# A change to a kernel

A Trainium2 kernel in raw Bass. Each change is traced through the code before it is run; then its result is given, and at the end why.

## The inputs

From the reference program:

~~~python
kernel_name = 'mk_hybrid_d1_jaxref_r8_acf71f'
_drawn_inputs = setup_inputs
def setup_inputs(seed: int=0):
    np.random.seed(seed)
    _w = jnp.asarray
    def _L0_attn_a_setup():
        import jax, jax.numpy as jnp
        import numpy as np
        import math
        D_MODEL = 128
        NUM_HEADS = 16
        key = jax.random.key(seed)
        k1, k2, k3 = jax.random.split(key, 3)
        B, S = (2, 256)
        x = jax.random.normal(k1, (B, S, D_MODEL), dtype=jnp.float32)
        W_kqv = jax.random.normal(k2, (D_MODEL, 3 * D_MODEL), dtype=jnp.float32) * (1.0 / math.sqrt(D_MODEL))
        m = jax.random.normal(k3, (NUM_HEADS, 1, 1), dtype=jnp.float32)
        return {'x': x, 'W_kqv': W_kqv, 'm': m}
    _L0_attn_a_in = _L0_attn_a_setup()
    def _L0_attn_b_setup():
        import jax, jax.numpy as jnp
        import numpy as np
        B, S, D, K = (4, 512, 128, 64)
        key = jax.random.key(seed)
        kx, kq, kk, kv, ko = jax.random.split(key, 5)
        scale = 1.0 / np.sqrt(D)
        return {'x': jax.random.normal(kx, (B, S, D), dtype=jnp.float32), 'Wq': jax.random.uniform(kq, (K, D), dtype=jnp.float32, minval=-scale, maxval=scale), 'Wk': jax.random.uniform(kk, (K, D), dtype=jnp.float32, minval=-scale, maxval=scale), 'Wv': jax.random.uniform(kv, (K, D), dtype=jnp.float32, minval=-scale, maxval=scale), 'Wo': jax.random.uniform(ko, (D, K), dtype=jnp.float32, minval=-1.0 / np.sqrt(K), maxval=1.0 / np.sqrt(K))}
    _L0_attn_b_in = _L0_attn_b_setup()
    def _L0_ffn_setup():
        import jax, jax.numpy as jnp
        import numpy as np
        D_MODEL = 128
        HIDDEN = 512
        NUM_EXPERTS = 8
        TOP_K = 2
        DEPTH = 12
        DEPTH_SCALE = 1.0 / np.sqrt(DEPTH)
        key = jax.random.key(seed)
        k_x, k_r, k_g, k_u, k_d = jax.random.split(key, 5)
        s_in = 1.0 / np.sqrt(D_MODEL)
        s_hid = 1.0 / np.sqrt(HIDDEN)
        return {'x': jax.random.normal(k_x, (2, 256, D_MODEL), dtype=jnp.float32), 'Wr': jax.random.normal(k_r, (D_MODEL, NUM_EXPERTS), dtype=jnp.float32) * s_in, 'Wg': jax.random.normal(k_g, (NUM_EXPERTS, D_MODEL, HIDDEN), dtype=jnp.float32) * s_in, 'Wu': jax.random.normal(k_u, (NUM_EXPERTS, D_MODEL, HIDDEN), dtype=jnp.float32) * s_in, 'Wd': jax.random.normal(k_d, (NUM_EXPERTS, HIDDEN, D_MODEL), dtype=jnp.float32) * s_hid}
    _L0_ffn_in = _L0_ffn_setup()
    _d = {'L0_attn_a_x': _L0_attn_a_in['x'], 'L0_attn_a_W_kqv': _L0_attn_a_in['W_kqv'], 'L0_attn_a_m': _L0_attn_a_in['m'], 'L0_attn_b_Wq': _L0_attn_b_in['Wq'], 'L0_attn_b_Wk': _L0_attn_b_in['Wk'], 'L0_attn_b_Wv': _L0_attn_b_in['Wv'], 'L0_attn_b_Wo': _L0_attn_b_in['Wo'], 'L0_ffn_Wr': _L0_ffn_in['Wr'], 'L0_ffn_Wg': _L0_ffn_in['Wg'], 'L0_ffn_Wu': _L0_ffn_in['Wu'], 'L0_ffn_Wd': _L0_ffn_in['Wd']}
    _x0 = _d['L0_attn_a_x']
    _d['L0_attn_a_x'] = jax.random.normal(jax.random.fold_in(jax.random.key(seed), 1), (4, 512, 128), dtype=_x0.dtype)
    del _x0
    return _d
def setup_inputs(seed=0):
    import zlib
    import numpy as np
    out = dict(_drawn_inputs(seed))
    spreads = {}
    factors = {}
    for name, (base, spread) in spreads.items():
        noise = np.random.default_rng([zlib.crc32(name.encode()), seed]).standard_normal(out[name].shape)
        drawn = base * np.exp(spread * noise) if base else spread * noise
        out[name] = jnp.asarray(drawn.astype(out[name].dtype))
    for name, factor in factors.items():
        out[name] = (out[name] * factor).astype(out[name].dtype)
    return out
~~~

## The kernel

This version passes the check below. Parts that the changes do not touch are left out, as marked.

~~~python
import concourse.bass as bass
from concourse import mybir
from contextlib import ExitStack
B, S, D = 4, 512, 128
P = 128
T = B * S // P
BT = S // P
H, HD = 16, 8
HG, GH = 4, 4
U = B * HG
E, HID = 8, 512
NJ = HID // P
K2 = 64
N_SLOT_TILES = (2 * B * S + E * (P - 1)) // P
ROW = D + E
NPART = 3
KROWS = 96
PROD0 = KROWS - NPART * NPART * HD
MROWS = KROWS + NPART
UC = GH * S
NEG = -1.0e30
EPS = 1e-5
SEG = [0, S, S + 384, S + 384 + 256]
PCOLS = 1280
MBANKS = [(0, 4, 0), (0, 2, 1), (2, 2, 1)] + [(a, 1, 2) for a in range(4)] + [(a, 1, 3) for a in range(4)]
NM = len(MBANKS)
XGROUPS = [(0, 2, 1, 0), (2, 2, 1, 0), (0, 2, 1, 1), (2, 2, 1, 1), (0, 4, 2, 2), (0, 4, 4, 3)]
NX = len(XGROUPS)
GROUPS_OF_KB = [2, 4, 5, 6]
def build(nc, x, wqk, wv, slopes, wq2, wk2, wv2, wo2, wr, wg, wu, wd, consts, pos_in, out):
    f32, bf16, i32 = mybir.dt.float32, mybir.dt.bfloat16, mybir.dt.int32
    ALU, ACT, AX = mybir.AluOpType, mybir.ActivationFunctionType, mybir.AxisListType
    ds = bass.ds
    ctx = ExitStack()
    with ctx:
        def sb(name, shape, dt=f32):
            return ctx.enter_context(nc.sbuf_tensor(name, shape, dt))
        def sem(name):
            return ctx.enter_context(nc.semaphore(name))
        def dram(name, shape, dt=f32):
            return nc.dram_tensor(name, shape, dt, kind="Internal").ap()
# ... lines 42 to 46 left out
        X = sb("X", [P, T, D])
        XW = sb("XW", [P, T, ROW])
        XNT = sb("XNT", [P, T * P])
        CON = sb("CON", [P, consts.shape[1]])
# ... lines 51 to 75 left out
        WQK = sb("WQK", [P, 2 * D])
        WV = sb("WV", [P, D])
# ... lines 78 to 81 left out
        WR = sb("WR", [P, E])
        WE = sb("WE", [P, 3, E * HID])
        WGU = WE[:, 0:2].rearrange("p i n -> p (i n)")
        WD = WE[:, 2]
        V = sb("V", [P, T, D])
        SCR = sb("SCR", [P, 5 * 4096], bf16)
        early = WE.rearrange("p k n -> p (k n)")
        BIAS = early[0:H, 0:5 * S].bitcast(bf16).rearrange("p (r t) -> p r t", r=10)
        POS = early[0:H, 5 * S:7 * S]
        QKR = [early[:, (7 + 2 * i) * S:(9 + 2 * i) * S].rearrange("p (a n) -> p a n", a=2) for i in range(2)]
        QKP = [early[:, (11 + 3 * g) * S:(14 + 3 * g) * S].bitcast(bf16).rearrange("p (c a n) -> p c a n", c=NPART, a=2)
# ... lines 93 to 97 left out
        QA = [sb(f"QA{i}", [MROWS, UC], bf16) for i in range(HG)]
        KA = [sb(f"KA{i}", [MROWS, UC], bf16) for i in range(HG)]
        PT = [SCR[:, 10240 * i:10240 * (i + 1)].bitcast(f32).rearrange("p (a n) -> p a n", a=GH)
              for i in range(2)]
        VU = [sb(f"VU{i}", [P, BT, GH, 32]) for i in range(2)]
# ... lines 103 to 108 left out
        OT = sb("OT", [P, S])
        rden = sb("rden", [P, BT, GH])
        NRM = [sb(f"NRM{i}", [P, BT, GH, HD]) for i in range(2)]
        PS = ctx.enter_context(nc.psum_tensor("PS", [P, 8, 512], f32))
        ld_x = [sem(f"ld_x{g}") for g in range(B)]
        ld_const, ld_wqkv, ld_small, ld_experts = sem("ld_const"), sem("ld_wqkv"), sem("ld_small"), sem("ld_experts")
        dve_chain, pool_chain, act_chain = sem("dve_chain"), sem("pool_chain"), sem("act_chain")
        ln_var, ln_centred, ln_std, ln_inverse = sem("ln_var"), sem("ln_centred"), sem("ln_std"), sem("ln_inverse")
        ln_done, ln_transposed, xnt_ready = sem("ln_done"), sem("ln_transposed"), sem("xnt_ready")
        consts_cast = sem("consts_cast")
        wq_scaled, k_ones, qk_proj, v_proj, v_copied = (
            sem("wq_scaled"), sem("k_ones"), sem("qk_proj"), sem("v_proj"), sem("v_copied"))
        part1, rest1, part2, part3 = sem("part1"), sem("rest1"), sem("part2"), sem("part3")
        parts_stored = [sem(f"parts_stored{g}") for g in range(B)]
        slopes_spread = sem("slopes_spread")
        bias_built, bias_stored, bias_loaded, slope_split = (
            sem("bias_built"), sem("bias_stored"), sem("bias_loaded"), sem("slope_split"))
        eps_ready = sem("eps_ready")
        vu_cleared = sem("vu_cleared")
        qk_loaded = [sem(f"qk_loaded{i}") for i in range(HG)]
        max_ready, max_used, st_ready, exp_done = (
            sem("max_ready"), sem("max_used"), sem("st_ready"), sem("exp_done"))
        cmax_transposed, negc_ready, cparts_ready, crows_loaded = (
            sem("cmax_transposed"), sem("negc_ready"), sem("cparts_ready"), [sem("crows_loaded0"), sem("crows_loaded1")])
        vu_ready, pv_done, ot_ready, to_ready, normed, x_added = (
            sem("vu_ready"), sem("pv_done"), sem("ot_ready"), sem("to_ready"), sem("normed"), sem("x_added"))
        std, rstd = stat[:, 0, :], stat[:, 1, :]
        def ln_stats(dve, link, LN, g):
            gs = slice(BT * g, BT * g + BT)
            for t in range(BT * g, BT * g + BT):
                last = nc.vector.bn_stats(half_stat[:, t, :], X[:, t, :])
            link(last)
            for t in range(BT * g, BT * g + BT):
                last = nc.vector.bn_aggr(mean_var[:, t, :], half_stat[:, t, :])
            last.then_inc(ln_var, 1)
            dve.wait_ge(ln_var, 4 * LN + g + 1)
            nc.vector.tensor_tensor(XW[:, gs, 0:D], X[:, gs, :], mean_var[:, gs, 0:1].to_broadcast([P, BT, D]),
                                    ALU.subtract).then_inc(ln_centred, 1)
        def ln_scale(dve, link, LN, g):
            gs = slice(BT * g, BT * g + BT)
            dve.wait_ge(ln_std, 4 * LN + g + 1)
            link(nc.vector.reciprocal(rstd[:, gs], std[:, gs]))
            dve.wait_ge(ln_centred, 4 * LN + g + 1)
            nc.vector.tensor_tensor(XW[:, gs, 0:D], XW[:, gs, 0:D], rstd[:, gs].unsqueeze(2).to_broadcast([P, BT, D]),
                                    ALU.mult).then_inc(ln_done, 1)
        def la_pool(pool):
            for g in range(2):
                gs = slice(BT * g, BT * g + BT)
                pool.wait_ge(ln_inverse, g + 1)
                pool.wait_ge(ln_centred, 12 + g + 1)
                nc.gpsimd.tensor_tensor(XW[:, gs, 0:D], XW[:, gs, 0:D],
                                        rstd[:, gs].unsqueeze(2).to_broadcast([P, BT, D]), ALU.mult).then_inc(ln_done, 1)
        def ln_scalar_std(act, LN, g):
            gs = slice(BT * g, BT * g + BT)
            act.wait_ge(ln_var, 4 * LN + g + 1)
            nc.scalar.activation(std[:, gs], mean_var[:, gs, 1], ACT.Sqrt, bias=eps[:, 0:1]).then_inc(ln_std, 1)
        def ln_scalar_copy(act, LN, g):
            act.wait_ge(ln_transposed, 4 * LN + g + 1)
            nc.scalar.activation(XNT[:, S * g:S * g + S], PS[:, g % 2, :], ACT.Copy).then_inc(xnt_ready, 1)
        def ln_tensor(pe, LN, g):
            pe.wait_ge(ln_done, 4 * LN + g + 1)
            if g >= 2:
                pe.wait_ge(xnt_ready, 4 * LN + g - 1)
            for t in range(BT):
                last = nc.tensor.transpose(PS[:, g % 2, P * t:P * t + P], XW[:, BT * g + t, 0:D], ident)
            last.then_inc(ln_transposed, 1)
# ... lines 175 to 177 left out
        OHS = sb("OHS", [P, T, E], bf16)[:, :, :]
# ... lines 179 to 182 left out
        OHLO = SCR[:, 0:4096].rearrange("p (c n) -> p c n", n=P)
        RHS = SCR[:, 4096:4096 + 6 * T * N_SLOT_TILES].rearrange("p (c k n) -> p c k n", c=2 * T, k=3)
# ... lines 185 to 196 left out
        G = [sb(f"G{i}", [P, ROW]) for i in range(4)]
# ... lines 198 to 206 left out
        def ffn_sems(f):
            names = ("onehots oh_tile oh_place xn_stored gath0 gath1 gath2 gath3 gcopied xT xt w gate up silu "
                     "h down wsel y scat0 scat1 carried y_loaded0 y_loaded1 y_loaded2 y_loaded3 out_sum pair_sum")
            return {**{n: sem(f"f{f}_{n}") for n in names.split()}, **ROUTE_SEMS}
        ROUTE_SEMS = {n: sem(n) for n in ("logits", "exp_arg", "pair_exp", "w1", "comb", "ohs", "totals", "prefix",
                                          "tokens", "gidx", "idx", "toff")}
        FS = [ffn_sems(0), ffn_sems(1)]
        DEPTH_SCALE = 12.0 ** -0.5
        NCH = 4
        def route_vector(dve, link, f):
            s = FS[f]
            m1, m2, k1, k2, dlt, w1, w2, ew = (rt[:, i, :] for i in range(8))
            def bt(a):
                return a.unsqueeze(2).to_broadcast([P, T, E])
            def be(a):
                return a.unsqueeze(1).to_broadcast([P, T, E])
            dve.wait_ge(s["logits"], f + 1)
            nc.vector.memset(y_free[:, :], 0.0).then_inc(s["y"], 1)
            LOG = PS[:, 2, 0:T * E].rearrange("p (t e) -> p t e", e=E)
# ... lines 226 to 231 left out
            link(nc.vector.reduce_max(m2, T1, AX.X))
            nc.vector.tensor_tensor(dlt, m2, m1, ALU.subtract).then_inc(s["exp_arg"], 1)
            link(nc.vector.tensor_tensor(T0, T1, bt(m2), ALU.is_ge))
            link(nc.vector.tensor_tensor(T0, T0, be(rev), ALU.mult))
# ... lines 236 to 256 left out
            C = 2 * T // NCH
# ... lines 258 to 283 left out
        def route_pool(pool, link, f):
# ... lines 285 to 292 left out
            C = 2 * T // NCH
# ... lines 294 to 299 left out
        def ffn_tensor(pe, f):
# ... lines 301 to 335 left out
            def transpose_x(q, rnd, n):
                pe.wait_ge(gath[q], 16 * (rnd + 1))
                if not isinstance(n, int) or n:
                    pe.wait_ge(s["xt"], n)
                nc.tensor.transpose(PS[:, 0, 0:P], G[q][:, 0:D], ident).then_inc(s["xT"], 1)
            def gate(par, n):
                pe.wait_ge(s["xt"], n + 1)
                pe.wait_ge(s["w"], n + 1)
                if not isinstance(n, int) or n:
                    pe.wait_ge(s["silu"], n)
                for j in range(NJ):
                    last = nc.tensor.matmul(PS[:, 1 + par, P * j:P * j + P], wcur[par][:, P * j:P * j + P],
                                            xt[par][:, :], start=True, stop=True)
                last.then_inc(s["gate"], 1)
            def up(par, n):
                if not isinstance(n, int) or n:
                    pe.wait_ge(s["h"], n)
                for j in range(NJ):
                    last = nc.tensor.matmul(PS[:, 3 + par, P * j:P * j + P], wcur[par][:, HID + P * j:HID + P * j + P],
                                            xt[par][:, :], start=True, stop=True)
                last.then_inc(s["up"], 1)
            def down(par, n, off):
                pe.wait_ge(s["h"], n + 1)
                pe.wait_ge(s["y"], n + 1)
                for j in range(NJ):
                    last = nc.tensor.matmul(PS[:, 6, 0:D], hs[par][:, P * j:P * j + P], WD[:, ds(off + P * j, P)],
                                            start=(j == 0), stop=(j == NJ - 1))
                last.then_inc(s["down"], 1)
            def tiles(r, left=None):
                for q in range(4 if left is None else left):
                    n, par, nxt = r * 4 + q, q % 2, (q + 1) % 2
                    if left is None or q + 1 < left:
                        gate(nxt, n + 1)
                    off = pe.value_load(te_off[0:1, ds(n, 1)], min_val=0, max_val=HID * (E - 1))
                    if left is None or q + 2 < left:
                        transpose_x((q + 2) % 4, r + (q + 2) // 4, n + 2)
                    if left is None or q + 1 < left:
                        up(nxt, n + 1)
                    down(par, n, off)
# ... lines 375 to 381 left out
        def ffn_scalar_route(act, f):
            s = FS[f]
            act.wait_ge(s["exp_arg"], f + 1)
            nc.scalar.activation(rt[:, 7, :], rt[:, 4, :], ACT.Exp).then_inc(s["pair_exp"], 1)
            C = 2 * T // NCH
            for c in range(NCH):
                cs = slice(C * c, C * c + C)
                act.wait_ge(s["onehots"], 2 * c + 1)
                nc.scalar.activation(RHS[:, cs, 2, :], RHS[:, cs, 0, :], ACT.Copy,
                                     scale=pcol if c < NCH // 2 else pcol2).then_inc(s["oh_place"], 1)
        def load_table(function):
            nc.scalar.activation(table_out[:, :], table_in[:, :], function)
        def ffn_scalar(act, f):
            s = FS[f]
            def xt_copy(par, n):
                act.wait_ge(s["xT"], n + 1)
                nc.scalar.activation(xt[par][:, :], PS[:, 0, 0:P], ACT.Copy).then_inc(s["xt"], 1)
            def weights(par, n):
                off = act.value_load(te_off2[0:1, ds(n, 1)], min_val=0, max_val=2 * HID * (E - 1))
                if not isinstance(n, int) or n >= 2:
                    act.wait_ge(s["up"], n - 1)
                nc.scalar.activation(wcur[par][:, :], WGU[:, ds(off, 2 * HID)], ACT.Copy).then_inc(s["w"], 1)
            def silu(par, n):
                act.wait_ge(s["gate"], n + 1)
                if not isinstance(n, int) or n >= 2:
                    act.wait_ge(s["down"], n - 1)
                nc.scalar.activation(hs[par][:, :], PS[:, 1 + par, :], ACT.Silu).then_inc(s["silu"], 1)
            def tiles(r, left=None):
                for q in range(2 if left is None else left):
                    n = r * 2 + q
                    if left is None or q + 2 < left:
                        weights(q % 2, n + 2)
                    if left is None or q + 1 < left:
                        silu((q + 1) % 2, n + 1)
                    if left is None or q + 2 < left:
                        xt_copy(q % 2, n + 2)
# ... lines 418 to 430 left out
        def ffn_vector(dve, f):
            s = FS[f]
            gath = [s["gath0"], s["gath1"], s["gath2"], s["gath3"]]
            def hprod(par, n):
                dve.wait_ge(s["silu"], n + 1)
                dve.wait_ge(s["up"], n + 1)
                nc.vector.tensor_tensor(hs[par][:, :], hs[par][:, :], PS[:, 3 + par, :], ALU.mult).then_inc(s["h"], 1)
            def weight(q, rnd, n):
                dve.wait_ge(gath[q], 16 * (rnd + 1))
                nc.vector.tensor_tensor(wsel[q % 2][:, :], G[q][:, D:ROW], tsel[:, ds(n, 1), :].rearrange("p a e -> p (a e)"),
                                        ALU.mult).then_inc(s["wsel"], 1)
                dve.wait_ge(s["wsel"], 2 * n + 1)
                nc.vector.reduce_sum(wslot[q][:, :], wsel[q % 2][:, :], AX.X).then_inc(s["wsel"], 1)
            def result(par, q, n):
                dve.wait_ge(s["down"], n + 1)
                dve.wait_ge(s["wsel"], 2 * n + 2)
                if not isinstance(n, int) or n >= 2:
                    dve.wait_ge([s["scat0"], s["scat1"]][par], (n - par) * 8)
                nc.vector.tensor_copy(scur[par][:, :], sidx[:, ds(n, 1)])
                nc.vector.tensor_scalar(ytile[par][:, :], PS[:, 6, 0:D], wslot[q][:, 0:1], None,
                                        ALU.mult).then_inc(s["y"], 1)
            def tiles(r, left=None, gathers=4):
                for q in range(4 if left is None else left):
                    n = r * 4 + q
                    if left is None or q + 2 < left:
                        weight((q + 2) % 4, r + (q + 2) // 4, n + 2)
                    if q < gathers:
                        nc.vector.tensor_copy(gcur[q][:, :], gidx[:, ds(n + 4, 1)]).then_inc(s["gcopied"], 1)
                    if left is None or q + 1 < left:
                        hprod((q + 1) % 2, n + 1)
                    result(q % 2, q, n)
# ... lines 462 to 464 left out
            tiles(0)
            groups, rest = N_SLOT_TILES // 4, N_SLOT_TILES % 4
            with dve.Fori(1, groups - 1) as r:
                tiles(r)
            tiles(groups - 1, gathers=rest)
            tiles(groups, left=rest, gathers=0)
        def carry_wait(pool, s, before):
            if not isinstance(before, int) or before:
                pool.wait_ge(s["carried"], before)
            nc.gpsimd.tensor_tensor(carrier[:, :], zeros16[:, 0:1], zeros16[:, 0:1], ALU.add).then_inc(s["carried"], 1)
        def ffn_pool(pool, f):
# ... lines 476 to 480 left out
            def gather(q, indices):
                nc.gpsimd.indirect_dma_start(G[q][:, :], None, xn_dram[f], bass.IndirectOffsetOnAxis(indices, axis=0),
                                             bounds_check=T * P - 1, oob_is_err=False).then_inc(gath[q], 16)
            def scatter(par, n, before):
                pool.wait_ge(s["y"], n + 2)
                carry_wait(pool, s, before)
                nc.gpsimd.indirect_dma_start(y_dram[f], bass.IndirectOffsetOnAxis(scur[par][:, 0:1], axis=0),
                                             ytile[par][:, :], None, bounds_check=(2 * T + 2) * P - 1,
                                             oob_is_err=True).then_inc(scat[par], 16)
            for n in range(4):
                gather(n, gidx[:, n:n + 1])
            def tiles(r, count=4, gathers=4):
                for q in range(count):
                    n = r * 4 + q
                    if q < gathers:
                        pool.wait_ge(s["xT"], n + 1)
                        pool.wait_ge(s["gcopied"], n + 1)
                        carry_wait(pool, s, 2 * n)
                        gather(q, gcur[q][:, 0:1])
                    scatter(q % 2, n, 2 * n + 1 if q < gathers else n + N_SLOT_TILES - 4)
            pool.wait_ge(s["idx"], f + 1)
            groups, rest = N_SLOT_TILES // 4, N_SLOT_TILES % 4
            tiles(0)
            with pool.Fori(1, groups - 1) as r:
                tiles(r)
            tiles(groups - 1, gathers=rest)
            tiles(groups, count=rest, gathers=0)
        def ffn_sync(sp, f):
            s = FS[f]
            sp.wait_ge(ln_done, 4 * (1 + 2 * f) + 4)
            sp.wait_ge(s["comb"], f + 1)
            sp.dma_start(xn_dram[f].rearrange("(p t) d -> p t d", p=P), XW[:, :, :]).then_inc(s["xn_stored"], 16)
            for i in range(2):
                sp.wait_ge(s[f"scat{i}"], 16 * ((N_SLOT_TILES + 1 - i) // 2))
            for g in range(B):
                for choice, Y in enumerate((Y0, Y1)):
                    y = y_dram[f][T * P * choice:T * P * (choice + 1), :].rearrange("(p t) d -> p t d", p=P)
                    sp.dma_start(Y[:, BT * g:BT * g + BT, :], y[:, BT * g:BT * g + BT, :]).then_inc(s[f"y_loaded{g}"], 16)
        def sum_outputs(dve, f, g):
            s = FS[f]
            gs = slice(BT * g, BT * g + BT)
            if g == 0:
                dve.wait_ge(s["y_loaded0"], 32)
                nc.vector.tensor_tensor(Y0[:, gs, :], Y0[:, gs, :], Y1[:, gs, :], ALU.add).then_inc(s["out_sum"], 1)
                dve.wait_ge(s["out_sum"], 1)
            else:
                dve.wait_ge(s["pair_sum"], g)
            nc.vector.tensor_tensor(X[:, gs, :], X[:, gs, :], Y0[:, gs, :], ALU.add).then_inc(s["out_sum"], 1)
            dve.wait_ge(s["out_sum"], g + 2)
        def pair_sums(pool, f):
            for g in range(1, B):
                pool.wait_ge(FS[f][f"y_loaded{g}"], 32)
                gs = slice(BT * g, BT * g + BT)
                nc.gpsimd.tensor_tensor(Y0[:, gs, :], Y0[:, gs, :], Y1[:, gs, :], ALU.add).then_inc(FS[f]["pair_sum"], 1)
        out_stored, cchain, rden_ready, ld_pos = (
            sem("out_stored"), sem("cchain"), sem("rden_ready"), sem("ld_pos"))
        block = ctx.enter_context(nc.Block())
        RN = SCR[:, 8192:10240].bitcast(f32).rearrange("p (a n) -> p a n", a=2)
        FE = SCR[:, 10240:12288].bitcast(f32).rearrange("p (a n) -> p a n", a=2)
        FQK = SCR[:, 12288:14336].bitcast(f32).rearrange("p (a n) -> p a n", a=2)
        AT = SCR[:, 14336:14336 + 2 * PCOLS].bitcast(f32)
        NT = SCR[:, 16896:16896 + 2 * S].bitcast(f32)
        V1 = sb("V1", [P, 2, BT, P])
        la = {n: sem("la_" + n) for n in ("proj", "vproj", "relu", "exp", "feat", "v", "a", "diag", "rest", "num", "nt",
                                          "fin", "den", "x")}
        def la_tensor(pe):
            def project(b):
                pe.wait_ge(xnt_ready, 8 + b + 1)
                xb = XNT[:, S * b:S * b + S]
                nc.tensor.matmul(PS[:, 2, :], WQ2[:, :, :].rearrange("p i k -> p (i k)"), xb, start=True, stop=True)
                nc.tensor.matmul(PS[:, 3, :], WK2[:, :, :].rearrange("p i k -> p (i k)"), xb, start=True,
                                 stop=True).then_inc(la["proj"], 1)
            def project_values(b):
                if b:
                    pe.wait_ge(la["v"], b)
                for t in range(BT):
                    last = nc.tensor.matmul(PS[:, 0, K2 * t:K2 * t + K2], XNT[:, S * b + P * t:S * b + P * t + P],
                                            WV2[:, :], start=True, stop=True)
                last.then_inc(la["vproj"], 1)
            def scores(b):
                pe.wait_ge(la["feat"], b + 1)
                for kb in range(BT):
                    if b or kb >= 2:
                        pe.wait_ge(la["diag"], BT * b + kb - 1)
                        if kb != 1:
                            pe.wait_ge(la["rest"], 3 * b + max(kb - 1, 0))
                    n = S - P * kb
                    nc.tensor.matmul(PS[:, 4 + kb % 2, 0:n], FQK[:, 1, P * kb:P * kb + P], FQK[:, 0, P * kb:S],
                                     start=True, stop=True).then_inc(la["a"], 1)
            def numerator(b):
                pe.wait_ge(la["v"], b + 1)
                if b:
                    pe.wait_ge(la["nt"], b)
                for kb in range(BT):
                    pe.wait_ge(la["diag"], BT * b + kb + 1)
                    pe.wait_ge(la["rest"], 3 * b + min(kb + 1, 3))
                    last = nc.tensor.matmul(PS[:, 1, P * kb:S], V1[:, b % 2, kb, :], AT[:, SEG[kb]:SEG[kb] + S - P * kb],
                                            start=(kb == 0), stop=(kb == BT - 1), skip_group_check=True)
                last.then_inc(la["num"], 1)
            def output(b):
                pe.wait_ge(la["nt"], b + 1)
                if b:
                    pe.wait_ge(la["x"], b)
                for qb in range(BT):
                    last = nc.tensor.matmul(PS[:, 6 + qb // 2, (D + 1) * (qb % 2):(D + 1) * (qb % 2 + 1)],
                                            NT[:, P * qb:P * qb + P], WO2[:, :], start=True, stop=True)
                last.then_inc(la["fin"], 1)
# ... lines 588 to 604 left out
        def la_scalar(act):
            def exponential(b):
                act.wait_ge(la["proj"], b + 1)
                nc.scalar.activation(RN, PS[:, 2:4, :], ACT.Relu, scale=-1.0).then_inc(la["relu"], 1)
                act.wait_ge(la["relu"], b + 1)
                nc.scalar.activation(FE, RN, ACT.Exp, scale=-1.0).then_inc(la["exp"], 1)
            def values(b):
                act.wait_ge(la["vproj"], b + 1)
                if b >= 2:
                    act.wait_ge(la["num"], b - 1)
                nc.scalar.activation(V1[:, b % 2, :, 0:K2], PS[:, 0, 0:BT * K2].rearrange("p (t m) -> p t m", m=K2),
                                     ACT.Copy).then_inc(la["v"], 1)
            def scores(b):
                for kb in range(BT - 1):
                    act.wait_ge(la["diag"], BT * b + kb + 1)
                    n = S - P * kb
                    nc.scalar.activation(AT[:, SEG[kb] + P:SEG[kb] + n], PS[:, 4 + kb % 2, P:n],
                                         ACT.Copy).then_inc(la["rest"], 1)
            load_table(ACT.Exp)
            exponential(0)
            ln_scalar_copy(act, 2, B - 2)
            ln_scalar_copy(act, 2, B - 1)
            values(0)
            for b in range(B):
                scores(b)
                if b + 1 < B:
                    exponential(b + 1)
                    values(b + 1)
                else:
                    ln_scalar_std(act, 3, 0)
                    ln_scalar_std(act, 3, 1)
                act.wait_ge(la["num"], b + 1)
                if b:
                    act.wait_ge(la["fin"], b)
                nc.scalar.activation(NT, PS[:, 1, :], ACT.Copy).then_inc(la["nt"], 1)
        def la_vector(dve, link):
            def features(b):
                dve.wait_ge(la["exp"], b + 1)
                nc.vector.scalar_tensor_tensor(FQK.rearrange("p a n -> p (a n)"),
                                               PS[:, 2:4, :].rearrange("p a n -> p (a n)"), 0.0,
                                               FE.rearrange("p a n -> p (a n)"), ALU.max,
                                               ALU.add).then_inc(la["feat"], 1)
# ... lines 647 to 659 left out
            def stats(b):
                dve.wait_ge(la["x"], b + 1)
                ln_stats(dve, link, 3, b)
# ... lines 663 to 687 left out
        def _(sp):
# ... lines 689 to 707 left out
            sp.wait_ge(bias_stored, 16 * 10)
            def load_operands(b, hg):
                cols = slice(UC * hg, UC * hg + UC)
                b1 = ds(b, 1)
                for i in range(NPART):
                    r0 = PROD0 + NPART * HD * i
                    sp.dma_start(QA[hg][r0:r0 + NPART * HD, :],
                                 rows_dram[b1, 0, i, :, cols].to_broadcast([NPART, HD, UC])).then_inc(qk_loaded[hg], 16)
                sp.dma_start(KA[hg][PROD0:KROWS, :],
                             rows_dram[b1, 1, :, :, cols].rearrange("o i d n -> o (i d) n")
                             .to_broadcast([NPART, NPART * HD, UC])).then_inc(qk_loaded[hg], 16)
            for g in range(B):
                sp.wait_ge(part3, g + 1)
                for a in range(2):
                    sp.dma_start(parts_dram[g, a].rearrange("i p t -> p i t"),
                                 QKP[g][:, :, a, :]).then_inc(parts_stored[g], 16)
                if g == 0:
                    for hg in range(HG):
                        for side, A in enumerate((QA, KA)):
                            loaded = crows_loaded[hg] if side == 0 and hg < 2 else bias_loaded
                            sp.dma_start(A[hg][0:PROD0, :].rearrange("r (h t) -> r h t", h=GH),
                                         bias_dram[side, :, GH * hg:GH * hg + GH, :]).then_inc(loaded, 16)
                    sp.wait_ge(parts_stored[0], 32)
                    for hg in range(3):
                        load_operands(0, hg)
# ... lines 733 to 740 left out
            def load_max(u, hg):
                sp.wait_ge(cparts_ready, u + 1)
                for i in range(NPART):
                    sp.dma_start(QA[hg][KROWS + i:KROWS + i + 1, :].rearrange("o (k t) -> o k t", t=P),
                                 cparts[hg % 2][:, i, :]).then_inc(crows_loaded[hg % 2], 16)
            def load_expert_part(b, j):
                e = b * 2 + j // 2
                if j % 2 == 0:
                    for i, w in enumerate((wg, wu)):
                        sp.dma_start(WGU[:, ds(e * (2 * HID) + HID * i, HID)],
                                     w[ds(e, 1)].rearrange("o p c -> (o p) c")).then_inc(ld_experts, 16)
                else:
                    sp.dma_start(WD[:, ds(e * HID, HID)].rearrange("p (j c) -> p j c", j=NJ),
                                 wd[ds(e, 1)].rearrange("o (j p) c -> p (o j) c", p=P)).then_inc(ld_experts, 16)
# ... lines 755 to 778 left out
        def _(pool):
            count = [0]
            def link(ins):
                count[0] += 1
                ins.then_inc(pool_chain, 1)
                pool.wait_ge(pool_chain, count[0])
# ... lines 785 to 789 left out
            link(nc.gpsimd.tensor_copy(slope_pb[:, 0:1], slope[:, :]))
            link(nc.gpsimd.tensor_tensor(slope_r[:, 0:1], slope[:, :], slope_pb[:, 0:1], ALU.subtract))
            link(nc.gpsimd.tensor_copy(slope_pb[:, 1:2], slope_r[:, 0:1]))
            link(nc.gpsimd.tensor_tensor(slope_r[:, 1:2], slope_r[:, 0:1], slope_pb[:, 1:2], ALU.subtract))
            link(nc.gpsimd.tensor_copy(slope_pb[:, 2:3], slope_r[:, 1:2]))
            nc.gpsimd.tensor_copy(slope_p[:, :], slope_pb[:, :]).then_inc(slope_split, 1)
# ... lines 796 to 798 left out
            link(nc.gpsimd.memset(zeros16[:, :], 0.0))
            for hg in range(HG):
                nc.gpsimd.memset(KA[hg][KROWS:MROWS, :], 1.0).then_inc(k_ones, 1)
            pool.wait_ge(k_ones, HG)
            for i in range(2):
                link(nc.gpsimd.memset(VU[i][:, :, :, :], 0.0))
                link(nc.gpsimd.memset(VU[i][:, :, :, HD:HD + 1], 1.0))
            link(nc.gpsimd.memset(WO2[:, :], 0.0))
            link(nc.gpsimd.memset(WO2[K2:K2 + 1, D:D + 1], 1.0))
            link(nc.gpsimd.memset(V1[:, :, :, :], 0.0))
            link(nc.gpsimd.memset(V1[:, :, :, K2:K2 + 1], 1.0))
            nc.gpsimd.memset(tok[:, :, :], 0.0).then_inc(vu_cleared, 1)
            def split_max(u, par):
                pool.wait_ge(negc_ready, u + 1)
                if not isinstance(u, int) or u >= 2:
                    pool.wait_ge(crows_loaded[par], 24 * (u - par) + 16)
                nc.gpsimd.tensor_tensor(cparts[par][:, 0, :], negc[par][:, :], zeros16[:, :],
                                        ALU.subtract).then_inc(cchain, 1)
                pool.wait_ge(cchain, 3 * u + 1)
                nc.gpsimd.tensor_tensor(negr[:, 0, :], negc[par][:, :], cparts[par][:, 0, :],
                                        ALU.subtract).then_inc(cchain, 1)
                pool.wait_ge(cchain, 3 * u + 2)
                nc.gpsimd.tensor_tensor(cparts[par][:, 1, :], negr[:, 0, :], zeros16[:, :],
                                        ALU.subtract).then_inc(cchain, 1)
                pool.wait_ge(cchain, 3 * u + 3)
                nc.gpsimd.tensor_tensor(cparts[par][:, 2, :], negr[:, 0, :], cparts[par][:, 1, :],
                                        ALU.subtract).then_inc(cparts_ready, 1)
            def unit_values(u, par, b, hg):
                pool.wait_ge(pv_done, u + 1)
                nc.gpsimd.tensor_copy(VU[par][:, :, :, 0:HD],
                                      V[:, ds(b * BT, BT), 32 * hg:32 * hg + 32]
                                      .rearrange("p t (a d) -> p t a d", a=GH)).then_inc(vu_ready, 1)
            def add_unit(u, par, b, hg):
                pool.wait_ge(normed, u + 2)
                xs = X[:, ds(b * BT, BT), 32 * hg:32 * hg + 32].rearrange("p t (a d) -> p t a d", a=GH)
                nc.gpsimd.tensor_tensor(xs, xs, NRM[par][:, :, :, :], ALU.add).then_inc(x_added, 1)
            def step(u, batch, hg, previous_batch, last=False):
                if not last:
                    split_max(u + 1, (hg + 1) % 2)
                unit_values(u, hg % 2, batch, hg)
                if previous_batch is not None:
                    add_unit(u - 1, (hg + 1) % 2, previous_batch, (hg + 3) % HG)
            nc.gpsimd.memset(carrier[:, :], 0.0).then_inc(x_added, 2)
            pool.wait_ge(v_copied, B)
            split_max(0, 0)
            step(0, 0, 0, None)
# ... lines 845 to 852 left out
                ffn_pool(pool, f)
                pair_sums(pool, f)
                if f == 0:
                    la_pool(pool)
        @block.scalar
        def _(act):
            def first_part(g):
                act.wait_ge(qk_proj, g + 1)
                nc.scalar.activation(QKP[g][:, 0], PS[:, 2 + 2 * (g % 2):4 + 2 * (g % 2), :], ACT.Copy).then_inc(part1, 1)
            def second_part(g):
                act.wait_ge(rest1, g + 1)
                nc.scalar.activation(QKP[g][:, 1], QKR[g % 2], ACT.Copy).then_inc(part2, 1)
            act.wait_ge(eps_ready, 1)
            ln_scalar_std(act, 0, 0)
            act.wait_ge(slope_split, 1)
            for i in range(NPART):
                nc.scalar.activation(BIAS[:, 2 + i, :], POS[:, 0:S], ACT.Identity, bias=slope_p[:, i:i + 1],
                                     scale=0.0).then_inc(slopes_spread, 1)
            ln_scalar_std(act, 0, 1)
            ln_scalar_copy(act, 0, 0)
            act.wait_ge(slopes_spread, NPART)
            for i in range(NPART):
                nc.scalar.activation(BIAS[:, 5 + i, :], BIAS[:, 2 + i, :], ACT.Copy,
                                     scale=-1.0).then_inc(bias_built, 1)
            ln_scalar_std(act, 0, 2)
            ln_scalar_copy(act, 0, 1)
            first_part(0)
            ln_scalar_std(act, 0, 3)
            second_part(0)
            first_part(1)
            ln_scalar_copy(act, 0, 2)
            second_part(1)
            first_part(2)
            ln_scalar_copy(act, 0, 3)
            second_part(2)
            first_part(3)
            second_part(3)
            def step(u, par, first=False):
                act.wait_ge(pv_done, u + 1)
                for k, (a0, na, per, kb) in enumerate(XGROUPS):
                    n = S - P * kb
                    act.wait_ge(st_ready, NX * u + k + 1)
                    bank = 2 + 2 * (k % 2)
                    nb = na // per
                    src = (PS[:, bank, 0:na * n].rearrange("p (a n) -> p a n", a=na) if nb == 1 else
                           PS[:, bank:bank + nb, 0:per * n] if per == 1 else
                           PS[:, bank:bank + nb, :].rearrange("p k (a n) -> p (k a) n", a=per))
                    nc.scalar.activation(PT[par][:, a0:a0 + na, SEG[kb]:SEG[kb] + n], src,
                                         ACT.Exp).then_inc(exp_done, 1)
                    if k == 3 and not first:
                        evacuate(u - 1)
            def evacuate(u):
                act.wait_ge(pv_done, u + 3)
                act.wait_ge(to_ready, u + 1)
                nc.scalar.activation(OT[:, :], PS[:, 6, :], ACT.Copy).then_inc(ot_ready, 1)
            step(0, 0, first=True)
            with act.Fori(0, B - 1) as b:
# ... lines 910 to 938 left out
        def _(pe):
            pe.wait_ge(ld_const, 16)
            def project(g):
                pe.wait_ge(xnt_ready, g + 1)
                if g >= 2:
                    pe.wait_ge(rest1, g - 1)
                xg = XNT[:, S * g:S * g + S]
                nc.tensor.matmul(PS[:, 2 + 2 * (g % 2), :], WQK[:, 0:D], xg, start=True, stop=True)
                nc.tensor.matmul(PS[:, 3 + 2 * (g % 2), :], WQK[:, D:2 * D], xg, start=True, stop=True).then_inc(qk_proj, 1)
                if g >= 2:
                    pe.wait_ge(v_copied, g - 1)
                for t in range(BT):
                    last = nc.tensor.matmul(PS[:, 6 + g % 2, P * t:P * t + P], XNT[:, S * g + P * t:S * g + P * t + P],
                                            WV[:, :], start=True, stop=True)
                last.then_inc(v_proj, 1)
            ln_tensor(pe, 0, 0)
            pe.wait_ge(wq_scaled, 1)
# ... lines 956 to 960 left out
            def max_bank(u, hg, k, index, first):
                a0, na, i = MBANKS[k]
                n = P * (i + 1)
                bank = (NM * hg + k) % 2
                if not (first and index < 2):
                    pe.wait_ge(max_used, index - 1)
                for a in range(a0, a0 + na):
                    seg = PS[:, bank, (a - a0) * n:(a - a0) * n + n]
                    nc.tensor.matmul(seg, QA[hg][0:KROWS, S * a + P * i:S * a + P * i + P],
                                     KA[hg][0:KROWS, S * a:S * a + n], start=(a == a0), stop=False,
                                     skip_group_check=True)
                diag = PS[:, bank, 0:na * n].rearrange("p (a n) -> p a n", a=na)[:, :, n - P:n]
                nc.tensor.matmul(diag, ident_b[:, :], mask_qk4[:, 0:na, :], start=False, stop=True,
                                 skip_group_check=True).then_inc(max_ready, 1)
            def transpose_max(u, par):
                pe.wait_ge(max_used, NM * (u + 1))
                if not isinstance(u, int) or u:
                    pe.wait_ge(negc_ready, u)
                if not isinstance(u, int) or u >= 2:
                    pe.wait_ge(normed, u - 1)
                nc.tensor.transpose(PS[0:GH * BT, 7, 0:P], cmax[par][:, :, :].rearrange("p a i -> p (a i)"),
                                    ident).then_inc(cmax_transposed, 1)
            def scores_t(u, hg, k):
# ... lines 984 to 997 left out
                last.then_inc(st_ready, 1)
            def values(u, par, kb):
                pe.wait_ge(exp_done, NX * u + GROUPS_OF_KB[kb] + 2)
                if kb == 0:
                    pe.wait_ge(vu_ready, u + 1)
                    pe.wait_ge(ot_ready, u + 1)
                for a in range(GH):
                    last = nc.tensor.matmul(PS[32 * a:32 * a + 32, 6, P * kb:S], VU[par][:, kb, a, :],
                                            PT[par][:, a, SEG[kb]:SEG[kb] + S - P * kb],
                                            start=(kb == 0), stop=(kb == BT - 1), skip_group_check=True)
                if kb == BT - 1:
                    last.then_inc(pv_done, 1)
            def transpose_out(u):
                pe.wait_ge(ot_ready, u + 2)
                for t in range(BT):
                    last = nc.tensor.transpose(PS[:, 7, P * t:P * t + P], OT[:, P * t:P * t + P], ident)
                last.then_inc(to_ready, 1)
            def step(u, batch, hg, lookahead=2, first=False):
                def maximum(*ks):
                    if lookahead == 2:
                        for k in ks:
                            max_bank(u + 2, (hg + 2) % HG, k, NM * (u + 2) + k, False)
                def previous(kb):
                    if not first:
                        values(u - 1, (hg + 1) % 2, kb)
                if lookahead == 2:
                    pe.wait_ge(qk_loaded[(hg + 2) % HG], 64 * (batch + (hg + 2) // HG + 1))
                maximum(0, 1)
                if lookahead >= 1:
                    transpose_max(u + 1, (hg + 1) % 2)
                pe.wait_ge(crows_loaded[hg % 2], 24 * (u - hg % 2) + 64)
                scores_t(u, hg, 0)
                maximum(2)
                scores_t(u, hg, 1)
                maximum(3)
                previous(0)
                maximum(4)
                scores_t(u, hg, 2)
                maximum(5)
                previous(1)
                maximum(6)
                scores_t(u, hg, 3)
                maximum(7)
                previous(2)
                previous(3)
                maximum(8)
                scores_t(u, hg, 4)
                maximum(9)
                scores_t(u, hg, 5)
                maximum(10)
                if not first:
                    if lookahead >= 1:
                        pe.wait_ge(negc_ready, u + 2)
                    else:
                        pe.wait_ge(normed, u)
                    transpose_out(u - 1)
            pe.wait_ge(bias_loaded, 6 * 16)
            pe.wait_ge(k_ones, HG)
            for i in range(2):
                pe.wait_ge(crows_loaded[i], 16)
            pe.wait_ge(exp_done, 2)
            for u in range(2):
                pe.wait_ge(qk_loaded[u], 64)
                for k in range(NM):
                    max_bank(u, u, k, NM * u + k, True)
                if u == 0:
                    transpose_max(0, 0)
            step(0, 0, 0, first=True)
            with pe.Fori(0, B - 1) as b:
                for j in range(1, HG + 1):
                    step(b * HG + j, b + j // HG, j % HG)
            for u in range(U - 3, U):
                step(u, B - 1, u % HG, lookahead=min(2, U - 1 - u))
            for kb in range(BT):
                values(U - 1, 1, kb)
            pe.wait_ge(normed, U)
            transpose_out(U - 1)
            for f in range(2):
                ffn_tensor(pe, f)
# ... lines 1077 to 1079 left out
        def _(dve):
            count = [0]
            def link(ins):
                count[0] += 1
                ins.then_inc(dve_chain, 1)
                dve.wait_ge(dve_chain, count[0])
            nc.vector.memset(table_in[:, :], 0.0)
            nc.vector.memset(eps[:, :], EPS).then_inc(eps_ready, 1)
            def stats(g):
                dve.wait_ge(ld_x[g], 16)
                ln_stats(dve, link, 0, g)
# ... lines 1091 to 1095 left out
            stats(3)
            dve.wait_ge(ld_const, 16)
            nc.vector.memset(ones_b[:, :], 1.0).then_inc(exp_done, 2)
            nc.vector.tensor_copy(upper_b[:, :], upper1)
            nc.vector.tensor_copy(ident_b[:, :], ident).then_inc(pv_done, 2)
            for a in range(GH):
                nc.vector.tensor_scalar(mask_kq[:, a, :], causal1, -NEG, NEG, ALU.mult, ALU.add)
            for a in range(GH):
                nc.vector.tensor_scalar(mask_qk4[:, a, :], upper1, NEG, None,
                                        ALU.mult).then_inc((normed, ot_ready, to_ready, consts_cast)[a], 1)
            def rest(g):
                dve.wait_ge(part1, g + 1)
                if g >= 2:
                    dve.wait_ge(part2, g - 1)
                nc.vector.tensor_tensor(QKR[g % 2], PS[:, 2 + 2 * (g % 2):4 + 2 * (g % 2), :], QKP[g][:, 0],
                                        ALU.subtract).then_inc(rest1, 1)
            def values(g):
                dve.wait_ge(v_proj, g + 1)
                nc.vector.tensor_copy(V[:, BT * g:BT * g + BT, :],
                                      PS[:, 6 + g % 2, :].rearrange("p (t n) -> p t n", t=BT)).then_inc(v_copied, 1)
            def third_part(g):
                dve.wait_ge(part2, g + 1)
                nc.vector.tensor_tensor(QKP[g][:, 2], QKR[g % 2], QKP[g][:, 1], ALU.subtract).then_inc(part3, 1)
            rest(0)
            ln_scale(dve, link, 0, 2)
            values(0)
            third_part(0)
            ln_scale(dve, link, 0, 3)
            for g in range(1, B):
                rest(g)
                values(g)
                third_part(g)
            def reduce(u, hg, k, index):
                a0, na, i = MBANKS[k]
                n = P * (i + 1)
                dve.wait_ge(max_ready, index + 1)
                nc.vector.reduce_max(cmax[hg % 2][:, a0:a0 + na, i],
                                     PS[:, (NM * hg + k) % 2, 0:na * n].rearrange("p (a n) -> p a n", a=na),
                                     AX.X).then_inc(max_used, 1)
            def negate(u, par):
                dve.wait_ge(cmax_transposed, u + 1)
                if not isinstance(u, int) or u:
                    dve.wait_ge(cparts_ready, u)
                nc.vector.tensor_scalar(negc[par][:, :], PS[0:GH * BT, 7, 0:P], -1.0, None,
                                        ALU.mult).then_inc(negc_ready, 1)
            def normalise(u, par):
                dve.wait_ge(to_ready, u + 2)
                o = PS[:, 7, :].rearrange("p (t a m) -> p t a m", t=BT, a=GH)
                nc.vector.reciprocal(rden[:, :, :], o[:, :, :, HD]).then_inc(rden_ready, 1)
                dve.wait_ge(rden_ready, u + 1)
                dve.wait_ge(x_added, u + 1)
                nc.vector.tensor_tensor(NRM[par][:, :, :, :].rearrange("p t a d -> p (t a) d"),
                                        PS[:, 7, :].rearrange("p (g m) -> p g m", m=32)[:, :, 0:HD],
                                        rden[:, :, :].rearrange("p t a -> p (t a)").unsqueeze(2)
                                        .to_broadcast([P, BT * GH, HD]), ALU.mult).then_inc(normed, 1)
            def step(u, hg, lookahead=2, first=False):
                for k in range(NM):
                    if lookahead == 2:
                        reduce(u + 2, (hg + 2) % HG, k, NM * (u + 2) + k)
                    if k == 1 and lookahead >= 1:
                        negate(u + 1, (hg + 1) % 2)
                if not first:
                    normalise(u - 1, (hg + 1) % 2)
# ... lines 1159 to 1193 left out
def kernel(**inputs):
# ... lines 1195 to 1203 left out
    consts = np.concatenate([
        (p == c), (c > p), (c >= p), row(128 * np.arange(T)), row(E - np.arange(E)), row(np.arange(E)),
        row(np.arange(40)), p, 2 * T * P + p, row(np.tile(np.arange(T), 2)), row(np.arange(P)),
# ... lines 1207 to 1218 left out
    args = {n: nc.dram_tensor(n, a.shape, mybir.dt.from_np(a.dtype), kind="ExternalInput").ap()
            for n, a in arrays.items()}
    args["out"] = nc.dram_tensor("out", (B, S, D), mybir.dt.float32, kind="ExternalOutput").ap()
# ... lines 1222 to 1225 left out
~~~

## The check

Each version is built for the chip and then run in the instruction-level simulator with its race detector on. The run must end, and the outputs must be finite and agree with the reference within bounds. A version can fail by a data race, a semaphore race, a deadlock, NaN or inf, wrong values, a read of memory that it has not written, or a refusal by the build. The simulator fills memory that was never written with NaN and refuses most reads of bytes that still belong to an earlier tile.

## Change 1, to the kernel above

~~~diff
--- before.py
+++ after.py
@@ -118,7 +118,8 @@
         consts_cast = sem("consts_cast")
         wq_scaled, k_ones, qk_proj, v_proj, v_copied = (
             sem("wq_scaled"), sem("k_ones"), sem("qk_proj"), sem("v_proj"), sem("v_copied"))
-        part1, rest1, part2, part3 = sem("part1"), sem("rest1"), sem("part2"), sem("part3")
+        part1, rest1, part2, part3, part3_pool = (
+            sem("part1"), sem("rest1"), sem("part2"), sem("part3"), sem("part3_pool"))
         parts_stored = [sem(f"parts_stored{g}") for g in range(B)]
         slopes_spread = sem("slopes_spread")
         bias_built, bias_stored, bias_loaded, slope_split = (
@@ -717,7 +718,10 @@
                              rows_dram[b1, 1, :, :, cols].rearrange("o i d n -> o (i d) n")
                              .to_broadcast([NPART, NPART * HD, UC])).then_inc(qk_loaded[hg], 16)
             for g in range(B):
-                sp.wait_ge(part3, g + 1)
+                if g < 2:
+                    sp.wait_ge(part3, g + 1)
+                else:
+                    sp.wait_ge(part3_pool, g - 1)
                 for a in range(2):
                     sp.dma_start(parts_dram[g, a].rearrange("i p t -> p i t"),
                                  QKP[g][:, :, a, :]).then_inc(parts_stored[g], 16)
@@ -808,6 +812,9 @@
             link(nc.gpsimd.memset(V1[:, :, :, :], 0.0))
             link(nc.gpsimd.memset(V1[:, :, :, K2:K2 + 1], 1.0))
             nc.gpsimd.memset(tok[:, :, :], 0.0).then_inc(vu_cleared, 1)
+            for g in range(2, B):
+                pool.wait_ge(part2, g + 1)
+                nc.gpsimd.tensor_tensor(QKP[g][:, 2], QKR[g % 2], QKP[g][:, 1], ALU.subtract).then_inc(part3_pool, 1)
             def split_max(u, par):
                 pool.wait_ge(negc_ready, u + 1)
                 if not isinstance(u, int) or u >= 2:
@@ -862,6 +869,10 @@
             def second_part(g):
                 act.wait_ge(rest1, g + 1)
                 nc.scalar.activation(QKP[g][:, 1], QKR[g % 2], ACT.Copy).then_inc(part2, 1)
+            def values(g):
+                act.wait_ge(v_proj, g + 1)
+                nc.scalar.activation(V[:, BT * g:BT * g + BT, :], PS[:, 6 + g % 2, :].rearrange("p (t n) -> p t n", t=BT),
+                                     ACT.Copy).then_inc(v_copied, 1)
             act.wait_ge(eps_ready, 1)
             ln_scalar_std(act, 0, 0)
             act.wait_ge(slope_split, 1)
@@ -881,12 +892,16 @@
             second_part(0)
             first_part(1)
             ln_scalar_copy(act, 0, 2)
+            values(0)
             second_part(1)
             first_part(2)
             ln_scalar_copy(act, 0, 3)
+            values(1)
             second_part(2)
             first_part(3)
+            values(2)
             second_part(3)
+            values(3)
             def step(u, par, first=False):
                 act.wait_ge(pv_done, u + 1)
                 for k, (a0, na, per, kb) in enumerate(XGROUPS):
@@ -1061,6 +1076,7 @@
                 for k in range(NM):
                     max_bank(u, u, k, NM * u + k, True)
                 if u == 0:
+                    pe.wait_ge(v_copied, B)
                     transpose_max(0, 0)
             step(0, 0, 0, first=True)
             with pe.Fori(0, B - 1) as b:
@@ -1105,26 +1121,19 @@
                                         ALU.mult).then_inc((normed, ot_ready, to_ready, consts_cast)[a], 1)
             def rest(g):
                 dve.wait_ge(part1, g + 1)
-                if g >= 2:
-                    dve.wait_ge(part2, g - 1)
                 nc.vector.tensor_tensor(QKR[g % 2], PS[:, 2 + 2 * (g % 2):4 + 2 * (g % 2), :], QKP[g][:, 0],
                                         ALU.subtract).then_inc(rest1, 1)
-            def values(g):
-                dve.wait_ge(v_proj, g + 1)
-                nc.vector.tensor_copy(V[:, BT * g:BT * g + BT, :],
-                                      PS[:, 6 + g % 2, :].rearrange("p (t n) -> p t n", t=BT)).then_inc(v_copied, 1)
             def third_part(g):
                 dve.wait_ge(part2, g + 1)
                 nc.vector.tensor_tensor(QKP[g][:, 2], QKR[g % 2], QKP[g][:, 1], ALU.subtract).then_inc(part3, 1)
             rest(0)
             ln_scale(dve, link, 0, 2)
-            values(0)
             third_part(0)
             ln_scale(dve, link, 0, 3)
-            for g in range(1, B):
-                rest(g)
-                values(g)
-                third_part(g)
+            rest(1)
+            third_part(1)
+            rest(2)
+            rest(3)
             def reduce(u, hg, k, index):
                 a0, na, i = MBANKS[k]
                 n = P * (i + 1)
~~~

### Trace

1. The diff, hunk by hunk.
   - Semaphores: `part3_pool` is added.
   - Sync: for g = 2, 3 the wait before the `parts_dram` stores becomes `part3_pool >= g - 1`, so 1 and 2.
   - Pool: after the memsets, for g = 2, 3, `QKP[g][:, 2] = QKR[g % 2] - QKP[g][:, 1]` after `part2 >= g + 1`.
   - Scalar: `values(g)` copies PSUM bank `6 + g % 2` to `V` and increments `v_copied`; four calls are interleaved.
   - Tensor: `pe.wait_ge(v_copied, B)` stands before `transpose_max(0, 0)`.
   - Vector: `values` and the `part2` wait in `rest` are removed; `third_part` runs for g = 0, 1 only, and `rest(2)`, `rest(3)` end the sequence.

2. Is the Pool subtraction legal? `QKR` and `QKP` are views of `early`, which is `WE`, in SBUF. The operands are f32 and bf16 with a bf16 output, shape [P, 2, 512]. No PSUM operand appears, and the Trainium skill (GPSIMD Engine Reference) bars GPSIMD from PSUM. Vector ran the same dtype mix. Pool is allowed these operands.

3. Does `rest(2)` overwrite `QKR[0]` too early? Its readers for g = 0 are `second_part(0)` on Scalar and `third_part(0)` on Vector. Vector executes `third_part(0)` after `part2 >= 1`, which means `second_part(0)` has finished. The removed wait for g = 2 was `part2 >= 1`; it is implied by the wait in `third_part(0)`, and `third_part(1)` waits `part2 >= 2`. For g = 3 the removed wait was `part2 >= 2`, passed in `third_part(1)`.
   Then the write after read on the same engine: `third_part(0)` reads `QKR[0]`; `ln_scale`, `rest(1)`, `third_part(1)` stand before `rest(2)`. For `QKR[1]`, `third_part(1)` is followed by `rest(2)`, then `rest(3)`. In the earlier order `third_part(1)` was followed by `rest(2)`, `values(2)`, `third_part(2)`, `rest(3)`. Vector's queue is strict FIFO, and its reads are assumed to precede a later instruction's writes through the pipe; the skill's stale-data measurement concerns read after write. On that assumption the order holds.

4. Does Pool's read of `QKR[0]` for g = 2 meet a later writer? Writers after `rest(2)` to that buffer: none in `rest(3)`, which takes `QKR[1]`. `early` is later overwritten by expert loads: `load_expert_part` writes `WGU` and `WD`. The expert loads come in lines on Sync after the printed stores; Sync must pass `part3_pool >= 2` before ending its g loop, and Pool's increment fires on completion. `load_expert_part` calls lie in left-out lines, but its definition follows the loop, so Sync issues them behind that wait. The stores reading `QKP[g]` are still guarded as before through `parts_stored`, whose counts are unchanged. Ordered.

5. Is Pool's input visible? `part2 >= g + 1` means `second_part(g)` completed, which itself waited `rest1 >= g + 1`. So `QKR[g % 2]` and `QKP[g][:, 1]` are both complete, transitively. `part2` increments are all from Scalar in order. `part3_pool` has a single incrementer; values 1 and 2 match waits 1 and 2. `part3` now reaches 2, and the printed waits on it are only 1 and 2.

6. Scalar `values(g)`: which waits formerly rode on Vector's copy? PE `project(g)` waits `v_copied >= g - 1` for g >= 2 before writing bank `6 + g % 2`. For g = 2 that needs `values(0)`, done on Scalar. Bank equality: g = 0, 2 use bank 6, g = 1, 3 use bank 7. The count is right, and the incrementer is one engine.

7. Can the order deadlock? Scalar: `first_part(0)`, `ln_scalar_std(3)`, `second_part(0)`, `first_part(1)`, `ln_scalar_copy(2)`, `values(0)`, `second_part(1)`, `first_part(2)`, `ln_scalar_copy(3)`, `values(1)`, `second_part(2)`, `first_part(3)`, `values(2)`, `second_part(3)`, `values(3)`.
   - `values(0)` needs `v_proj` 1: `project(0)`, no g waits. The PE order of transposes and projects is in left-out lines 956 to 960. `first_part(1)` needs `project(1)` K/Q, so `project(0)` with its values has already been issued before it.
   - `first_part(2)` needs `project(2)` QK, which waits `rest1 >= 1`; and PE reaching it has issued `project(1)` in full, which waits on nothing of `v_copied`. The values matmuls of `project(2)` need `v_copied >= 1`, from `values(0)`, earlier on Scalar.
   - `values(1)` needs `project(1)` values: closed likewise.
   - `first_part(3)` needs `project(3)`, behind `project(2)` values, behind `values(0)`: done. `project(3)` needs `rest1 >= 2`, from `rest(1)`, which needs `part1` 2. `project(3)` QK needs `xnt_ready` 4, from `ln_scalar_copy(3)`, already earlier.
   - `values(2)` needs `v_proj` 3; `values(3)` needs `v_proj` 4, behind `v_copied >= 2`. Both are met.
   - Vector: `third_part(0)` precedes `ln_scale(3)`; `part2` 1 comes from `second_part(0)`, after `ln_scalar_std(3)`, which needs `ln_var` 4 from `stats(3)`, earlier on Vector. Then `rest(1)` needs `part1` 2, from `first_part(1)`, before `ln_scalar_copy(2)`. `third_part(1)` needs `second_part(1)`, after `ln_scalar_copy(2)` and `values(0)`, all available. `ln_done` 4 came earlier on Vector.

8. Pool: does its new wait stall anything upstream? It stands after `vu_cleared`. `k_ones` and `slope_split` are earlier. Pool then goes to `v_copied >= B` and `split_max(0, 0)`. `part2` reaches 4 without Pool: `second_part(3)` needs `rest(3)`, which needs `part1` 4. `first_part(3)` writes `QKP[3][:, 0]`. No loop back to Pool. Sync's g = 0 loads do not wait on `part3_pool`; the later hg 3 load is in left-out lines, and its producer is no Pool wait on Sync that Pool precedes.

9. PSUM reuse after the projections. Bank 7 is written by `transpose_max(0, 0)`; the new `v_copied >= 4` covers `values(3)` reading bank 7. Formerly Vector's `reduce` (through `max_used`) stood behind the copies. Bank 6 is next written by PE `values(0, ..)` in step 1, behind the same PE wait. Banks 2 to 5 are next written by `scores_t(0, ..)`, formerly behind what? Readers are `first_part(g)` on Scalar and `rest(g)` on Vector. `transpose_max(0, 0)` waits `max_used >= 11`, and Vector's reduces follow `rest(3)`; in-order completion on that strict FIFO queue covers it, and `first_part` precedes `rest`.
   Banks 0 and 1 are used by `max_bank(0, ...)` before the new wait: readers were `ln_scalar_copy`, all finished before `project(3)` through `xnt_ready`.

10. Does `V` reach its reader? `unit_values` on Pool runs after `v_copied >= B`, now signalled by Scalar. Could the SCR-based `PT` or another buffer alias `V`? `V` has its own `sb`. Scalar's `Copy` of f32 PSUM into SBUF is legal, and bank 6/7 collisions between PE writing one and Scalar reading the other involve different banks.

11. Partial-order questions on the tail: does any reader rely on `part3` reaching 4? Of the printed lines only Sync waits on it. Lines 733 to 740 and 1091 to 1095 are left out; no guess is made. Riskiest new access: Scalar's read of bank 7 in `values(3)` against `transpose_max(0, 0)`, closed by `pe.wait_ge(v_copied, B)`; next, `rest(2)` over Scalar's read of `QKR[0]`, closed by `third_part(0)`'s `part2` wait. No fault remains, so the forecast is a pass.

Verdict before the run: it passes the check (chance of passing: 88 in 100).

### Result

The version passed the check.

## Why change 1 passed

A near version failed with a data race:

~~~text
PsumBankConflict: PSUM bank conflict (core 0): PE WRITE(PS) and the earlier Activation READ(PS) both use PSUM bank 7, partitions 0-31, and nothing orders them: the earlier instruction is Activation instruction #26 and engine PE is only synchronized with Activation instructions through #23.
Prior Instruction I-1160 : ACT Activation wait:S[v_proj]>=4 out=[dt.float32@V_set+1536:[[2048, 128], [1, 512]]] in=[dt.float32@PS_set+3584:[[4096, 128], [1, 512]], 0, 1, 0] func=ActivationFunctionType.Copy  update:S[v_copied]++1
[cut]
~~~

From that version to this one:

~~~diff
--- before.py
+++ after.py
@@ -1077,4 +1077,5 @@
                     max_bank(u, u, k, NM * u + k, True)
                 if u == 0:
+                    pe.wait_ge(v_copied, B)
                     transpose_max(0, 0)
             step(0, 0, 0, first=True)
~~~

The weakest place is PSUM bank 7. `values(3)` now reads `PS[:, 6 + g % 2, :]` on Scalar, while `transpose_max(0, 0)` writes `PS[0:GH * BT, 7, 0:P]` on PE.

Before the change the reader was Vector, whose copies came ahead of its `reduce` calls. The wait `max_used >= NM * (u + 1)`, 11 for unit 0, therefore covered them. That wait still reaches Vector's `rest(3)`, and through `part1` Scalar's `first_part(3)`, but nothing later on Scalar.

The near version shows this. Counted in the printed Scalar code, `first_part(3)` is instruction 23, and `values(2)`, `second_part(3)` and `values(3)` are 24 to 26. The message says PE is synchronized "through #23" and names #26, waiting `S[v_proj]>=4` and updating `v_copied`. Its PE side is cut; bank 7 and partitions 0-31 make the 16-partition transpose the likely writer.

The only differing line, `pe.wait_ge(v_copied, B)`, needs all four copies complete, so #26 precedes the transpose. The rule, that accesses by two engines to one bank and quadrant must be ordered, comes from the message and from the Trainium skill (PSUM — Partial Sum Buffer). Bank 6 is behind the same wait.

The trace in hindsight. The forecast was right. Step 9 decided it: it names bank 7, the former cover through `max_used`, and the new wait, which is the near version's single differing line. 

Step 3 assumes that a Vector instruction's reads precede a later one's writes "through the pipe"; no quoted rule states that. Step 7 rests on the PE order in left-out lines, step 4 partly on the left-out expert load and `parts_stored` lines, and step 9's banks 2 to 5 on the left-out `scores_t`. The pass settles these doubts for the simulator, step 3's assumption apart and the Pool operands of step 2 included; a chip was not run.

To carry over. When a PSUM evacuation moves from one engine to another, check whether the next PE write to that bank was ordered only through the old engine's later instructions, and count how far its waits reach on the new engine.
